# A change to a kernel

A Trainium2 kernel in raw Bass. Each change is traced through the code before it is run; then its result is given, and at the end why.

## The inputs

From the reference program:

~~~python
kernel_name = 'mk_sandwich_d2_jaxref_r4_eda5b8'
~~~

The reference program's inputs, by name, type and shape:

~~~text
L0_attn_x: float32 [8, 512, 256]
L0_attn_Wq: float32 [256, 1024]
L0_attn_Wk: float32 [256, 1024]
L0_attn_Wv: float32 [256, 1024]
L0_attn_Wo: float32 [1024, 256]
L0_attn_bo: float32 [256]
L0_ffn_weight: float32 [256, 256]
L0_ffn_disha: float32 [64, 256]
L1_attn_Wq: float32 [256, 256]
L1_attn_bq: float32 [256]
L1_attn_Wk: float32 [2, 256, 256]
L1_attn_bk: float32 [2, 256]
L1_attn_Wv: float32 [2, 256, 256]
L1_attn_bv: float32 [2, 256]
L1_attn_Wo: float32 [256, 256]
L1_attn_bo: float32 [256]
L1_attn_ln_g: float32 [256]
L1_attn_ln_b: float32 [256]
L1_ffn_wg: float32 [64, 256]
L1_ffn_shared_w1: float32 [1536, 256]
L1_ffn_shared_w2: float32 [256, 768]
L1_ffn_expert_w1: float32 [64, 1536, 256]
L1_ffn_expert_w2: float32 [64, 256, 768]
~~~

## The kernel

This version passes the check below. Parts that the changes do not touch are left out, as marked.

~~~python
from contextlib import ExitStack
import concourse.bass as bass
from concourse import mybir
from concourse.alu_op_type import AluOpType as ALU
ACT = mybir.ActivationFunctionType
AX = mybir.AxisListType.X
F32, BF16, U32 = mybir.dt.float32, mybir.dt.bfloat16, mybir.dt.uint32
P = 128
B, N, D = 8, 512, 256
T = N // P
C = D // P
H, DH = 16, 64
HP = H // 2
INNER = H * DH
L1H = 16
L1N = 1024
KS = 2
NE, TOPK, FFN, CAP = 64, 8, 768, 160
FC = FFN // P
CAPR = CAP - P
GROUP = P // CAPR
RING = 2 * GROUP
SLOTS = NE * CAP
ROW = D + NE + 1
EARLY = 5
LATE = B - EARLY
EPS_LN = 1e-5
EPS_F32 = 2.0 ** -23
MASKED = 1e33
LOWEST = -3e38
W1C = 2 * FFN * C
EWC = W1C + FC * D
ATT_STEPS, POST_STEPS = 19, 178
RSQRT_GUESS = float(0x5F3759DF)
def slope(h):
    return 1.0 / (2.0 ** (8.0 / H)) ** (h + 1)
def at(i, per, n):
    reg, k = i
    return k * per + n if reg is None else reg * per + (k * per + n)
def nth(j, k):
    return (None if j is None else RING * j, k)
def group(j, k, per):
    return at((None if j is None else RING // GROUP * j, k // GROUP), per, per)
def before(i):
    return (i[0], i[1] - 1)
def after(i):
    return (i[0], i[1] + 1)
def index(i):
    reg, k = i
    return k if reg is None else reg + k
def bass_sandwich(nc, x, wq, wk, wv, wo, bo, ffn_w, ffn_d, l1_wq, l1_wqT, l1_bq, l1_wk, l1_bk, l1_wv, l1_bv,
                  l1_wo, l1_bo, ln_g, ln_b, wgT, sw, ew, out):
    disp = nc.dram_tensor("disp", [SLOTS, ROW], F32).ap()
    acc = nc.dram_tensor("acc", [B * N + CAP, D], F32).ap()
    x3_d = nc.dram_tensor("x3_d", [B, P, T * D], F32).ap()
    hT_d = nc.dram_tensor("hT_d", [B, P, C * N], F32).ap()
    x_v = x.rearrange("b (t p) d -> b p t d", p=P)
    acc_v = acc[0:B * N].rearrange("(b t p) d -> b p t d", b=B, p=P)
    out_v = out.rearrange("b (t p) d -> b p t d", p=P)
    ctx = ExitStack()
    with ctx:
        def sb(name, shape, dt=F32):
            return ctx.enter_context(nc.sbuf_tensor(name, shape, dt))
        def sem(name):
            return ctx.enter_context(nc.semaphore(name))
        bank = [ctx.enter_context(nc.psum_tensor(f"bank{i}", [P, 512], F32)) for i in range(8)]
        ident = sb("ident", [P, P])
        dist = sb("dist", [P, N])
        tri = sb("tri", [P, P], BF16)
        ones_b = sb("ones_b", [P, P], BF16)
        ones_f = sb("ones_f", [P, P])
        blocks = sb("blocks", [P, P])
        ebase = sb("ebase", [P, NE])
        big_w = sb("big_w", [P, 2 * EWC])
        wq_s, wk_s, wv_s = (big_w[:, j * C * INNER:(j + 1) * C * INNER].rearrange("p (c f) -> p c f", c=C)
                            for j in range(3))
        wo_s = big_w[:, 3 * C * INNER:3 * C * INNER + HP * D].rearrange("p (h d) -> p h d", h=HP)
        bo_b = sb("bo_b", [P, D])
        weff = sb("weff", [P, C, D])
        disha2 = sb("disha2", [P, D])
        a_q = sb("a_q", [P, C, D])
        a_k = sb("a_k", [P, KS, C, D])
        a_v = sb("a_v", [P, KS, C, D])
        bq_c = sb("bq_c", [P, C])
        bk_c = sb("bk_c", [P, KS, C])
# ... lines 86 to 112 left out
        stats_a, stats_p = (sb(f"stats{i}", [P, T, 6]) for i in range(2))
        mv_a, mv_p = (sb(f"mv{i}", [P, T, 2]) for i in range(2))
        vare_a, vare_p = (sb(f"vare{i}", [P, T]) for i in range(2))
        rstd_a, rstd_p = (sb(f"rstd{i}", [P, T]) for i in range(2))
        newton_a, newton_p = (sb(f"newton{i}", [P, T]) for i in range(2))
        gram = sb("gram", [P, C, D + 4])
# ... lines 119 to 160 left out
        def chunks(x_):
            return x_[:].rearrange("p t d -> p (t d)").rearrange("p (c n) -> p c n", c=C)
# ... lines 163 to 165 left out
        RB = len(hT_early)
# ... lines 167 to 172 left out
        post_loaded, setup_made, zeros_made = sem("post_loaded"), sem("setup_made"), sem("zeros_made")
        ident_made, scales_made, setup_dve, setup_pe, ready = (
            sem("ident_made"), sem("scales_made"), sem("setup_dve"), sem("setup_pe"), sem("ready"))
        xs_loaded, xs_used, x1_loaded, x1_used = sem("xs_loaded"), sem("xs_used"), sem("x1_loaded"), sem("x1_used")
        att_order, x_normed = sem("att_order"), sem("x_normed")
# ... lines 178 to 211 left out
        ROUNDS = 3
        R_FFN, R_L1O, R_MOE = range(ROUNDS)
        NORMS = 4
        N_FFN, N_L1, N_L1O, N_MOE = range(NORMS)
        ROWS = 6
        PA, PB = 6, 7
        S_BANKS = 0, 1, 3
        RING_BANKS = 4, 5
        SENDS = -(-T * TOPK // (HP - 1))
        TENSOR_AT = {(3, "b"): ("ffn_T",), (3, "q"): ("ffn",), (4, "k"): ("gram",), (4, "e"): ("t1",),
                     (5, "q"): ("state",), (5, "e"): ("rows",), (6, "k"): ("l1o_T",), (6, "e"): ("l1wo",),
                     (0, "k"): ("moe_T",), (0, "e"): ("logits",)}
        SCALAR_AT = {(3, "b"): ("ffn_T",), (4, "k"): ("gram",), (6, "k"): ("l1o_T",), (0, "k"): ("moe_T",),
                     (0, "e"): ("gates",)}
        VECTOR_AT = {(0, "C"): ("gates1", "gates2", "slots"), (1, "A"): ("wo_norm",), (1, "B"): ("x1_sum",),
# ... lines 227 to 229 left out
        X_AT = {(4, "B"): "means", (5, "B"): "rsqrt", (6, "B"): "scale"}
        RING_AT = {(7, "b"): (("X", 0), ("X", 1)), (7, "k"): (("V", 0), ("V", 1)), (0, "e"): (("V", 2), ("V", 3)),
                   (1, "b"): (("V", 4),), (2, "b"): (("V", 5),), (3, "k"): (("V", 6),), (4, "b"): (("V", 7),),
                   (5, "b"): (("L", 0), ("L", 1)), (5, "k"): (("Q", 0), ("Q", 1))}
        EARLY_RING = (("X", 0), ("X", 1), ("V", 0), ("V", 1), ("V", 2), ("V", 3))
        def ring_units(g, slot, post, following):
            units = RING_AT.get((g, slot), ())
            return [u for u in units if (post or u[0] not in "LQ") and
                    (following or not (u[0] == "X" or u[0] == "V" and u[1] < T))]
        def ring_numbers(post, following):
            order = []
            for g in (*range(1, HP), 0):
                order += ring_units(g, "b", post, following)
                order += [("T", g, 0, u) for u in range(3)]
                order += ring_units(g, "q", post, following)
                order += [("T", g, 1, u) for u in range(3)]
                order += ring_units(g, "k", post, following)
                order += [("O", g)]
                order += ring_units(g, "e", post, following)
            return {key: n for n, key in enumerate(order)}
        RING_FIRST, RING_LOOP, RING_LAST = (
            ring_numbers(False, True), ring_numbers(True, True), ring_numbers(True, False))
        RING_UNITS = len(RING_LOOP)
        RING_START = len(EARLY_RING) + len(RING_FIRST) - RING_UNITS
        assert RING_UNITS % 2 == 0 and RING_START % 2 == 0 and len(EARLY_RING) % 2 == 0
        def ring_number(a, key):
            if a == "early":
                return EARLY_RING.index(key)
            if a[0] is None and a[1] == 0:
                return len(EARLY_RING) + RING_FIRST[key]
            return RING_START + (RING_LAST if a[0] is None and a[1] == B - 1 else RING_LOOP)[key]
        def ring_count(a, key, back=0):
            n = ring_number(a, key) + 1 - back
            return n if a == "early" or (a[0] is None and a[1] == 0) else at(a, RING_UNITS, n)
        def ring_bank(a, key):
            return bank[RING_BANKS[ring_number(a, key) % 2]]
        def step_pairs(a, g, following):
            now = (a, g) if g else following and (following, 0)
            prev = (a, g - 1) if g else (a, HP - 1)
            if 0 < g < HP - 1:
                nxt = (a, g + 1)
            else:
                nxt = following and (following, 0 if g else 1)
            return now, prev, nxt
        def t_unit(a, n):
            g = n // 2 + 1
            return (a, ("T", g % HP, n % 2, 2))
        steps = [(i, f) for i in range(EARLY) for f in range(FC + 1)]
        CHAIN = ["wo_sum", "unit", "wo_norm", "unit", "x1_sum", "unit", "x1_norm", "unit", "ffn_T", "unit", "ffn",
# ... lines 279 to 283 left out
        COLS = [(t + 1) * P for t in range(T)]
        S_UNITS = [[(3, 0)], [(2, 0), (0, 3 * P)], [(1, 0)]]
        P_AT = {3: 0, 2: 512, 0: 896, 1: 1024}
        T_UNITS = [[(0, 0)], [(1, 0), (3, 384)], [(2, 0)]]
        T_AT = {0: 0, 1: 512, 3: 896, 2: 1024}
        T_BASE = [0, 512, 1024]
        T_COLS = [512, 512, 256]
        OUT_AFTER = 2
        FINISH_ORDER = [0, EARLY, 1, 2, EARLY + 1, 3, 4]
        HALVES = (0, 2), (2, 4)
        block = ctx.enter_context(nc.Block())
        N_POST = 12 + 4 * KS
        N_ZEROS = 2 + LATE + 2
        N_MADE = 18
# ... lines 298 to 320 left out
            def load_xs(a):
                sp.wait_ge(xs_used, at(a, 1, 0))
                sp.dma_start(xs[:], x_v[index(a)]).then_inc(xs_loaded, 16)
# ... lines 324 to 335 left out
            def batch_out(p):
                sp.wait_ge(x3_ready, at(p, 1, 1))
                sp.dma_start(x3_d[index(p)], x2[:].rearrange("p t d -> p (t d)")).then_inc(batch_stores, 16)
                sp.wait_ge(xTp_ready, at(p, C * ROUNDS, C * ROUNDS))
                sp.dma_start(hT_d[index(p)], hT[:].rearrange("p c n -> p (c n)")).then_inc(batch_stores, 16)
                sp.wait_ge(batch_stores, at(p, 32, 32))
                sp.sem_inc(stored, 1)
            def next_x(a, p):
                sp.wait_ge(x1_used, at(p, 1, 1))
                sp.dma_start(x1[:], x_v[index(a)]).then_inc(x1_loaded, 16)
# ... lines 346 to 350 left out
            def load_early(n):
                sp.dma_start(hT_early[n % RB], hT_d[n].rearrange("p (c n) -> p c n", c=C)
                             ).then_inc(early_loaded[n % RB], 16)
            def load_w1(e, s):
                sp.dma_start(ew_s[:, s, 0:W1C], ew[e][:, 0:W1C]).then_inc(w1_loaded[s], 16)
            def load_w2(e, s):
                sp.dma_start(ew_s[:, s, W1C:EWC], ew[e][:, W1C:EWC]).then_inc(w2_loaded[s], 16)
# ... lines 358 to 378 left out
            def load_rows(e, s):
                sp.dma_start(xb[:, s], disp_e[e][0:P]).then_inc(xb_loaded[s], 16)
            def load_remainders(j, k):
                for r in range(GROUP):
                    sp.dma_start(xbr[r * CAPR:(r + 1) * CAPR], disp_e[index(nth(j, k + r))][P:CAP]
                                 ).then_inc(xbr_loaded, 16)
                g = index((None if j is None else RING // GROUP * j, k // GROUP))
                with nc.allow_non_contiguous_dma(reason="the remainders' token column"):
                    sp.dma_start(token_f[:], disp_g[g][P:CAP, :, D + NE:ROW]).then_inc(xbr_loaded, 16)
# ... lines 388 to 415 left out
            def store_out(b, tiles):
                t0, t1 = tiles
                sp.dma_start(out_v[b][:, t0:t1], acc_f[:, b, t0:t1]).then_inc(out_stored, 16)
            sp.wait_ge(ebo_free, NE + RING)
            for b in FINISH_ORDER + [B - 1]:
                sp.dma_start(acc_f[:, b], acc_v[b]).then_inc(sums_loaded[b], 16)
                if b < B - 1:
                    sp.dma_start(x3_f[b], x3_d[b].rearrange("p (t d) -> p t d", d=D)).then_inc(sums_loaded[b], 16)
            for n, b in enumerate(FINISH_ORDER):
                sp.wait_ge(f_made, n + 1)
                store_out(b, (0, T))
            for n, tiles in enumerate(HALVES):
                sp.wait_ge(f_last, n + 1)
                store_out(B - 1, tiles)
            sp.wait_ge(out_stored, 16 * (len(FINISH_ORDER) + len(HALVES)))
        @block.gpsimd
        def _(pool):
            g = nc.gpsimd
            g.memset(ident[:], 0.0).then_inc(ident_made, 1)
            pool.wait_ge(ident_made, 1)
            g.affine_select(out=ident[:], in_=ident[:], compare_op=ALU.not_equal, fill=1.0, base=0,
                            pattern=[[-1, P]], channel_multiplier=1).then_inc(ident_made, 1)
            g.memset(ones_b[:], 1.0).then_inc(setup_made, 1)
            g.memset(ones_f[:], 1.0).then_inc(setup_made, 1)
            g.memset(blocks[:], 2.0 ** -20 * (1024.0 / L1N) ** 2).then_inc(setup_made, 1)
            g.memset(tri[:], 1.0).then_inc(setup_made, 1)
            g.memset(cum[:], 0.0).then_inc(setup_made, 1)
            g.memset(qpad[:], 0.0).then_inc(setup_made, 1)
            g.memset(xn[:], 1.0).then_inc(setup_made, 1)
            g.memset(y[:], 0.0).then_inc(setup_made, 1)
            g.memset(send[:], 0.0).then_inc(setup_made, 1)
            g.memset(slot[:], SLOTS).then_inc(setup_made, 1)
            g.iota(dist[:], pattern=[[1, N]], base=P - N, channel_multiplier=-1,
                   allow_small_or_imprecise_dtypes=True).then_inc(setup_made, 1)
            g.iota(ebase[:], pattern=[[-CAP, NE]], base=SLOTS, channel_multiplier=0,
                   allow_small_or_imprecise_dtypes=True).then_inc(setup_made, 1)
            g.iota(token[:], pattern=[[P, T]], base=0, channel_multiplier=1,
                   allow_small_or_imprecise_dtypes=True).then_inc(setup_made, 1)
            pool.wait_ge(setup_made, N_MADE - 5)
            g.iota(send[:, :, D + NE], pattern=[[P, T]], base=B * N, channel_multiplier=1,
                   allow_small_or_imprecise_dtypes=True).then_inc(setup_made, 1)
            g.affine_select(out=tri[:], in_=tri[:], compare_op=ALU.is_gt, fill=0.0, base=0,
                            pattern=[[1, P]], channel_multiplier=-1).then_inc(setup_made, 1)
            g.affine_select(out=dist[:], in_=dist[:], compare_op=ALU.is_ge, fill=MASKED, base=N - P,
                            pattern=[[-1, N]], channel_multiplier=1).then_inc(setup_made, 1)
            blk = blocks[:].rearrange("p (h e) -> p h e", e=D // L1H)
            g.affine_select(out=blk, in_=blk, compare_op=ALU.is_ge, fill=0.0, base=0,
                            pattern=[[-(D // L1H), P // (D // L1H)], [0, D // L1H]],
                            channel_multiplier=1).then_inc(setup_made, 1)
            pool.wait_ge(setup_made, N_MADE - 1)
            g.affine_select(out=blk, in_=blk, compare_op=ALU.is_ge, fill=0.0, base=D // L1H - 1,
                            pattern=[[D // L1H, P // (D // L1H)], [0, D // L1H]],
                            channel_multiplier=-1).then_inc(setup_made, 1)
            pool.sem_inc(slot_ready, 1)
            def normalise(a, n):
                pool.wait_ge(exped, at(a, H * T, (n + 1) * T))
                pool.wait_ge(rsum_ready, at(a, H, n + 1))
                for t in range(T):
                    pr = prob[:, n % 4, P_AT[t]:P_AT[t] + COLS[t]]
                    i = g.tensor_tensor(pr, pr, rsum[:, n, t:t + 1].to_broadcast([P, COLS[t]]), ALU.mult)
                i.then_inc(probs, 1)
            def send_rows(t, k):
                g.indirect_dma_start(out=disp, out_offset=bass.IndirectOffsetOnAxis(ap=slot[:, t, k:k + 1], axis=0),
                                     in_=send[:, t, :], in_offset=None, bounds_check=SLOTS - 1,
                                     oob_is_err=False).then_inc(dispatched, 16)
            def sent(r):
                pool.wait_ge(dispatched, at(r, 16 * T * TOPK, 16 * T * TOPK))
                pool.sem_inc(rows_sent, 1)
            def slots_wait(r):
                pool.wait_ge(slot_ready, at(r, 1, 1))
                pool.sem_inc(pool_passed, 1)
            for n in range(H):
                normalise((None, 0), n)
            for n in range(2):
                normalise((None, 1), n)
            pool.wait_ge(zeros_made, 16 * N_ZEROS)
            def iteration(a, r, following):
                slots_wait(r)
                for g in range(1, HP):
                    for s in range(2):
                        normalise(a, 2 * g + s)
                    for j in range((g - 1) * SENDS, min(g * SENDS, T * TOPK)):
                        send_rows(j // TOPK, j % TOPK)
                sent(r)
                if following is not None:
                    for n in range(2):
                        normalise(following, n)
            with pool.Fori(0, B - 2) as b:
                iteration((b, 1), (b, 0), (b, 2))
            iteration((None, B - 1), (None, B - 2), None)
            for r in range(B - 1, B + 1):
                slots_wait((None, r))
                for j in range(T * TOPK):
                    send_rows(j // TOPK, j % TOPK)
                sent((None, r))
            for i in range(RB):
                pool.wait_ge(early_stored[i], 32 if i == 0 else 16)
            pool.sem_inc(ebo_free, RING)
            with pool.Fori(0, NE // RING) as j:
                for s in range(RING):
                    e = nth(j, s)
                    rows, half = slice(s % GROUP * CAPR, (s % GROUP + 1) * CAPR), s // GROUP
                    if s % GROUP == 0:
                        pool.wait_ge(ebr_ready, group(j, s, 1))
                    pool.wait_ge(ebo_ready, at(e, 1, 1))
                    pool.sem_inc(pool_passed, 1)
                    for src, idx in ((ebo[:, s], token_e[:, s:s + 1]), (ebr[rows, half], token_r[:, s:s + 1])):
                        g.indirect_dma_start(out=acc, out_offset=bass.IndirectOffsetOnAxis(ap=idx, axis=0),
                                             in_=src, in_offset=None, bounds_check=B * N + CAP - 1,
                                             compute_op=ALU.add).then_inc(added, 16)
                    pool.wait_ge(added, at(e, 32, 32))
                    pool.sem_inc(ebo_free, 1)
            for n, b in enumerate(FINISH_ORDER):
                pool.wait_ge(f_scaled, (n + 1) * T)
                pool.wait_ge(sums_loaded[b], 32)
                g.tensor_tensor(acc_f[:, b], acc_f[:, b], x3_f[b], ALU.add).then_inc(f_made, 1)
        @block.scalar
        def _(act):
            a = nc.scalar
            def a_copy(dst, src):
                return a.activation(dst, src, ACT.Copy)
            def q_evac(i, hp):
                act.wait_ge(q_psum, at(i, HP, hp + 1))
                for s in range(2):
                    half = slice(s * DH, (s + 1) * DH)
                    a.activation(qpad[half, hp % 2, s], bank[2][half], ACT.Copy,
                                 scale=qscale[half, hp:hp + 1]).then_inc(q_ready, 1)
            def exps(i, n):
                act.wait_ge(max_ready, at(i, H, n + 1))
                for t in (3, 2, 0, 1):
                    at_t = slice(P_AT[t], P_AT[t] + COLS[t])
                    a.activation(prob[:, n % 4, at_t], prob[:, n % 4, at_t], ACT.Exp, bias=negmax[:, n, t:t + 1],
                                 scale=slope(n), accum_out=psumm[:, n, t:t + 1]).then_inc(exped, 1)
            def probs_out(a_, g, s, u):
                key = ("T", g, s, u)
                act.wait_ge(ring_psum, ring_count(a_, key))
                a_copy(pT[:, s, T_BASE[u]:T_BASE[u] + T_COLS[u]],
                       ring_bank(a_, key)[:, 0:T_COLS[u]]).then_inc(ring_ready, 1)
            def out_evac(a_, g, hp):
                act.wait_ge(ring_psum, ring_count(a_, ("O", g)))
                a_copy(oT[:, hp], ring_bank(a_, ("O", g))[:]).then_inc(ring_ready, 1)
            def ring_evac(a_, key):
                kind, m = key
                src = ring_bank(a_, key)[:]
                act.wait_ge(ring_psum, ring_count(a_, key))
                if kind == "X":
                    a_copy(xT[:, m], src).then_inc(ring_ready, 1)
                elif kind == "V":
                    a_copy(v_s[:, m % T, m // T * 512:(m // T + 1) * 512], src).then_inc(ring_ready, 1)
                elif kind == "L":
                    a_copy(xTp[:, m], src).then_inc(ring_ready, 1)
                else:
                    a.activation(qTp[:, m], src, ACT.Identity, bias=bq_c[:, m:m + 1]).then_inc(ring_ready, 1)
            def xT_evac(p, r, dst):
                for c in range(C):
                    act.wait_ge(transposed, at(p, C * ROUNDS, r * C + c + 1))
                    a_copy(dst[:, c], bank[PA + c][:]).then_inc(xTp_ready, 1)
# ... lines 573 to 593 left out
            def extras(a_, g, slot, p, following):
                if p is not None:
                    for part in SCALAR_AT.get((g, slot), ()):
                        post(p, part)
                for key in ring_units(g, slot, p is not None, following is not None):
                    ring_evac(a_, key)
# ... lines 600 to 631 left out
            for g in (*range(1, HP), 0):
                step(first, g, None, (None, 1))
                if g == 4:
                    act.wait_ge(post_loaded, 16 * N_POST)
                    for c in range(C):
                        a.activation(lnb_b[:, c], ones_f[:], ACT.Copy, scale=lnb_c[:, c:c + 1]).then_inc(setup_pe, 1)
            act.wait_ge(ready, 1)
            with act.Fori(0, B - 2) as b:
# ... lines 640 to 643 left out
            def shared_silu(i, f):
                act.wait_ge(sh_psum, at(i, 2 * FC, 2 * f + 1))
                if f >= 2:
                    act.wait_ge(sact_ready, at(i, FC, f - 1))
                a.activation(sil[:, f % 2], bank[2 * (f % 2)][:], ACT.Silu).then_inc(ssil_ready, 1)
# ... lines 649 to 671 left out
                else:
                    post(last, part)
            def silu(e, half):
                act.wait_ge(h_psum, at(e, 4, 2 * half + 1))
                a.activation(sil[:, half, 0:3 * CAP], bank[2 * half][:, 0:3 * CAP], ACT.Silu).then_inc(sil_ready, 1)
            def rows_back(j, k):
                e, s = nth(j, k), k % RING
                act.wait_ge(ebo_psum, at(e, 1, 1))
                act.wait_ge(ebo_free, at(e, 1, 1))
                act.wait_ge(tags_ready, at(e, 2, 2))
                a.activation(ebo[:, s], bank[5][:, 0:D], ACT.Copy, scale=gate_e[:, s:s + 1]).then_inc(ebo_ready, 1)
                if s % GROUP == GROUP - 1:
                    half = s // GROUP
                    act.wait_ge(rtags_ready, group(j, k, GROUP + 1))
                    a.activation(ebr[:, half], bank[5][:, D:2 * D], ACT.Copy,
                                 scale=gate_r[:, half:half + 1]).then_inc(ebr_ready, 1)
            for half in range(2):
                silu((None, 0), half)
            with act.Fori(0, NE // RING - 1) as j:
                for k in range(RING):
                    silu(nth(j, k + 1), 0)
                    rows_back(j, k)
                    silu(nth(j, k + 1), 1)
            for k in range(NE - RING, NE - 1):
                silu((None, k + 1), 0)
                rows_back(None, k)
                silu((None, k + 1), 1)
            rows_back(None, NE - 1)
            for n in range(LATE):
                for f in range(FC):
                    shared_silu((None, n + EARLY), f)
        @block.vector
        def _(dve):
            v = nc.vector
            def fixed():
                dve.sem_inc(passed, 1)
            def means(did, in_order, src, stats, mv, vare, tiles=(0, T)):
                t0, t1 = tiles
                for t in range(t0, t1):
                    did(v.bn_stats(stats[:, t, :], src(t)))
                in_order()
                fixed()
                for t in range(t0, t1):
                    did(v.bn_aggr(mv[:, t, :], stats[:, t, :]))
                in_order()
                did(v.tensor_scalar(vare[:, t0:t1], mv[:, t0:t1, 1], EPS_LN, None, ALU.add))
                in_order()
            def rsqrt(did, in_order, vare, rstd, newton, tiles=(0, T)):
                r_, n_, v_ = (x_[:, tiles[0]:tiles[1]] for x_ in (rstd, newton, vare))
                did(v.tensor_scalar(r_.bitcast(U32), v_.bitcast(U32), -0.5, RSQRT_GUESS, ALU.mult, ALU.add))
                for _ in range(3):
                    in_order()
                    did(v.tensor_tensor(n_, r_, r_, ALU.mult))
                    in_order()
                    did(v.scalar_tensor_tensor(out=n_, in0=n_, scalar=-0.5, in1=v_, op0=ALU.mult, op1=ALU.mult))
                    in_order()
                    did(v.scalar_tensor_tensor(out=r_, in0=n_, scalar=1.5, in1=r_, op0=ALU.add, op1=ALU.mult))
                in_order()
            def x_norm(i, part):
                def did(ins):
                    x_count[0] += 1
                    return ins.then_inc(att_order, 1)
                def in_order():
                    dve.wait_ge(att_order, at(i, ATT_STEPS, x_count[0]))
                if part == "means":
                    x_count[0] = 0
                    dve.wait_ge(xs_loaded, at(i, 16, 16))
                    means(did, in_order, lambda t: xs[:, t, :], stats_a, mv_a, vare_a)
                elif part == "rsqrt":
                    rsqrt(did, in_order, vare_a, rstd_a, newton_a)
                    assert x_count[0] == ATT_STEPS, x_count[0]
                else:
                    if i[0] is not None or i[1] > 1:
                        dve.wait_ge(ring_psum, ring_count(before(before(i)), ("X", 1)))
                    elif i[1] == 1:
                        dve.wait_ge(ring_psum, ring_count("early", ("X", 1)))
                    for t in range(T):
                        v.tensor_scalar(xa[:, t], xs[:, t, :], mv_a[:, t, 0:1], rstd_a[:, t:t + 1], ALU.subtract,
                                        ALU.mult).then_inc(x_normed, 1)
                    dve.wait_ge(x_normed, at(i, T, T))
                    dve.sem_inc(xs_used, 1)
            x_count = [0]
            def k_evac(i, hp):
                dve.wait_ge(k_psum, at(i, HP, hp + 1))
                v.tensor_copy(kT[:, hp % 2], bank[2][:]).then_inc(k_ready, 1)
            def bias_and_max(i, n):
                if i[0] is not None or i[1] or n >= 4:
                    dve.wait_ge(ring_psum, ring_count(*t_unit(i if n >= 4 else before(i), n - 4)))
                for u, unit in enumerate(S_UNITS):
                    dve.wait_ge(scores, at(i, 3 * H, 3 * n + u + 1))
                    fixed()
                    for t, col in unit:
                        v.tensor_tensor_reduce(
                            out=prob[:, n % 4, P_AT[t]:P_AT[t] + COLS[t]],
                            in0=bank[S_BANKS[u]][:, col:col + COLS[t]], in1=dist[:, N - COLS[t]:N],
                            scale=1.0, scalar=LOWEST, op0=ALU.subtract, op1=ALU.max,
                            accum_out=rawmax[:, n, t:t + 1]).then_inc(biased, 1)
                dve.wait_ge(biased, at(i, H * T, (n + 1) * T))
                v.tensor_scalar(negmax[:, n], rawmax[:, n], -slope(n), None, ALU.mult).then_inc(max_ready, 1)
            def reciprocals(i, n):
                dve.wait_ge(exped, at(i, H * T, (n + 1) * T))
                v.reciprocal(rsum[:, n, :], psumm[:, n, :]).then_inc(rsum_ready, 1)
            count = [0]
            def post(p, part):
                def did(ins):
                    count[0] += 1
                    return ins.then_inc(post_order, 1)
                def in_order():
                    dve.wait_ge(post_order, at(p, POST_STEPS, count[0]))
                def scale(dst, src, signal=None):
                    for t in range(T):
                        ins = v.tensor_scalar(dst(t), src(t), mv_p[:, t, 0:1], rstd_p[:, t:t + 1], ALU.subtract,
                                              ALU.mult)
                        if signal is None:
                            did(ins)
                        else:
                            ins.then_inc(signal, 1)
                    if signal is None:
                        in_order()
                def xn_t(t):
                    return xn[:, t, 0:D]
                def y_t(t):
                    return y[:, t, :]
                def rows(t):
                    return bank[PA + t // 2][:, (t % 2) * D:(t % 2 + 1) * D]
                def whole(x_):
                    return x_[:].rearrange("p t d -> p (t d)")
                def add_bias(j, bias):
                    return did(v.tensor_tensor(y[:, 2 * j:2 * j + 2],
                                               bank[PA + j][:].rearrange("p (t d) -> p t d", d=D),
                                               bias[:].rearrange("p (a d) -> p a d", a=1).to_broadcast([P, 2, D]),
                                               ALU.add))
                def per_tile(x_, n):
                    return x_[:].rearrange("p (t a) -> p t a", a=1).to_broadcast([P, T, n])
                def sums(src):
                    means(did, in_order, src, stats_p, mv_p, vare_p)
                def norm(dst, src, signal=None):
                    rsqrt(did, in_order, vare_p, rstd_p, newton_p)
                    scale(dst, src, signal)
                if part == "wo_sum":
# ... lines 812 to 819 left out
                elif part == "x1_sum":
                    dve.wait_ge(x1_loaded, at(p, 16, 16))
                    did(v.tensor_tensor(whole(x1), whole(x1), whole(y), ALU.add))
                    in_order()
                    sums(lambda t: x1[:, t, :])
# ... lines 825 to 831 left out
                elif part == "x2_sum":
                    dve.wait_ge(stored, at(p, 1, 1))
                    v.tensor_tensor(whole(x2), whole(x1), whole(y), ALU.add).then_inc(x1_used, 1)
                    dve.wait_ge(x1_used, at(p, 1, 1))
                    sums(lambda t: x2[:, t, :])
                elif part == "x2_norm":
                    norm(xn_t, lambda t: x2[:, t, :], normed)
                elif part == "t1":
                    for k in range(KS):
                        dve.wait_ge(t1_psum, at(p, KS, k + 1))
                        for m in range(C):
                            v.scalar_tensor_tensor(out=t1[:, k, m], in0=bv_b[:, k], scalar=gram[:, m, D:D + 1],
                                                   in1=bank[PA + k][:, m * D:(m + 1) * D], op0=ALU.mult,
                                                   op1=ALU.add).then_inc(t1_ready, 1)
                elif part == "state":
                    dve.wait_ge(state_psum, at(p, 2, 2))
                    did(v.scalar_tensor_tensor(out=u_b[:], in0=bv_b[:], scalar=float(N),
                                               in1=bank[PB][:].rearrange("p (k d) -> p k d", k=KS), op0=ALU.mult,
                                               op1=ALU.add))
                    in_order()
                    for k in range(KS):
                        for c in range(C):
                            did(v.scalar_tensor_tensor(
                                out=st[:, k, c], in0=u_b[:, k, c * P:(c + 1) * P], scalar=bk_c[:, k, c:c + 1],
                                in1=bank[PA][:, (k * C + c) * P:(k * C + c + 1) * P], op0=ALU.mult, op1=ALU.add))
                    in_order()
                    did(v.tensor_tensor(st[:, 0], st[:, 0],
                                        blocks[:].rearrange("p (a e) -> p a e", a=1).to_broadcast([P, C, P]),
                                        ALU.mult))
                    in_order()
                    v.tensor_tensor(sbd[:], st[:, 0], st[:, 1], ALU.mult).then_inc(sbd_ready, 1)
                elif part == "l1_sum":
                    dve.wait_ge(rows_psum, at(p, ROWS, 4))
# ... lines 865 to 876 left out
                elif part == "x3_sum":
                    v.tensor_tensor(whole(x2), whole(x2), whole(y), ALU.add).then_inc(x3_ready, 1)
                    dve.wait_ge(x3_ready, at(p, 1, 1))
                    sums(lambda t: x2[:, t, :])
                elif part == "x3_norm":
                    rsqrt(did, in_order, vare_p, rstd_p, newton_p)
                    dve.wait_ge(rows_sent, at(p, 1, 1))
                    scale(lambda t: hn[:, t], lambda t: x2[:, t, :], normed)
                elif part == "gates1":
# ... lines 886 to 888 left out
                    in_order()
                    v.tensor_scalar(nlmax[:], nlmax[:], -1.0, None, ALU.mult).then_inc(lmax_ready, 1)
                elif part == "gates2":
                    dve.wait_ge(lexp_ready, at(p, T, T))
                    did(v.reciprocal(rlsum[:], lsum[:]))
                    in_order()
                    did(v.tensor_tensor(gates[:], lexp[:], per_tile(rlsum, NE), ALU.mult))
                    in_order()
                    fixed()
# ... lines 898 to 905 left out
                    did(v.tensor_scalar(sel[:], rest[:], -1.0, None, ALU.is_equal))
                    did(v.tensor_reduce(den[:], top8[:], AX, ALU.add))
                    in_order()
                    did(v.tensor_scalar(den[:], den[:], EPS_F32, None, ALU.max))
                    in_order()
                    did(v.reciprocal(den[:], den[:]))
                    did(v.tensor_tensor(wdense, gates[:], sel[:], ALU.mult))
                    did(v.tensor_copy(send[:, :, D + NE], token[:]))
                    in_order()
                    did(v.tensor_tensor(wdense, wdense, per_tile(den, NE), ALU.mult))
                    did(v.tensor_scalar(token[:], token[:], float(N), None, ALU.add))
                elif part == "slots":
                    dve.wait_ge(rank_psum, at(p, 1, 1))
                    rank = bank[PB][:, T * NE:2 * T * NE].rearrange("p (t e) -> p t e", e=NE)
                    v.scalar_tensor_tensor(out=valid[:], in0=rank, scalar=float(CAP), in1=sel[:],
                                           op0=ALU.is_lt, op1=ALU.mult).then_inc(ranks_read, 1)
                    v.tensor_tensor(key[:], ebase[:].rearrange("p (a e) -> p a e", a=1).to_broadcast([P, T, NE]), rank,
                                    ALU.subtract).then_inc(ranks_read, 1)
                    did(v.tensor_reduce(cum_add[:], sel[:].rearrange("p t e -> p e t"), AX, ALU.add))
                    dve.wait_ge(ranks_read, at(p, 2, 2))
                    did(v.tensor_tensor(key[:], key[:], valid[:], ALU.mult))
                    in_order()
                    did(v.tensor_tensor(cum[:], cum[:], cum_add[:], ALU.add))
                    in_order()
                    fixed()
                    for t in range(T):
                        v.max(key8[:, t], key[:, t]).then_inc(key8_ready, 1)
                    dve.wait_ge(key8_ready, at(p, T, T))
                    v.tensor_scalar(slot[:], key8[:], -1.0, float(SLOTS), ALU.mult, ALU.add).then_inc(slot_ready, 1)
                    assert count[0] == POST_STEPS, count[0]
            def extras(g, at_slot, p, following):
                if p is not None:
                    for part in VECTOR_AT.get((g, at_slot), ()):
                        post(p, part)
                if following is not None and (g, at_slot) in X_AT:
                    x_norm(following, X_AT[g, at_slot])
# ... lines 942 to 969 left out
            def setup(ins):
                made[0] += 1
                ins.then_inc(setup_dve, 1)
            made = [0]
            for g in (*range(1, HP), 0):
                step(first, g, None, (None, 1))
                if g == 3:
                    dve.wait_ge(post_loaded, 16 * N_POST)
                    for c in range(C):
                        diag = slice(c * P, (c + 1) * P)
                        setup(v.tensor_tensor(weff[:, c], weff[:, c], disha2[:], ALU.add))
                        setup(v.tensor_tensor(a_q[:, c, diag], a_q[:, c, diag], ident[:], ALU.add))
                        setup(v.tensor_scalar(l1wo_s[:, c], l1wo_raw[:, c], lng_c[:, c:c + 1], None, ALU.mult))
                elif g == 4:
                    for c in range(C):
                        diag = slice(c * P, (c + 1) * P)
                        for k in range(KS):
                            setup(v.tensor_tensor(a_k[:, k, c, diag], a_k[:, k, c, diag], ident[:], ALU.add))
                            setup(v.tensor_tensor(a_v[:, k, c, diag], a_v[:, k, c, diag], ident[:], ALU.add))
                elif g == 7:
                    dve.wait_ge(setup_pe, C + 1)
                    setup(v.tensor_tensor(l1bo_b[:], l1bo_b[:], bank[PA][:, 0:D], ALU.add))
                    dve.wait_ge(setup_dve, made[0])
                    dve.sem_inc(ready, 1)
# ... lines 994 to 1001 left out
            def gate(i, f):
                dve.wait_ge(ssil_ready, at(i, FC, f + 1))
                dve.wait_ge(sh_psum, at(i, 2 * FC, 2 * f + 2))
                v.tensor_tensor(act_s[:, f], sil[:, f % 2], bank[2 * (f % 2) + 1][:], ALU.mult).then_inc(sact_ready, 1)
            done = 0
            for part in CHAIN:
# ... lines 1008 to 1014 left out
            def rows_in(e):
                dve.wait_ge(xb_psum, at(e, 1, 1))
                v.tensor_copy(xbT[:, :, CAPR:CAP], bank[6][:, 0:C * P].rearrange("p (c n) -> p c n", c=C)
                              ).then_inc(xbT_ready, 1)
                v.tensor_copy(xbT[:, :, 0:CAPR], xr_psum[:, :, e[1] % GROUP]).then_inc(xbT_ready, 1)
            def gate_column(src, e):
                return src[:, bass.ds(index((e[0], e[1] + D)), 1)]
            def tags(e):
                s = e[1] % RING
                dve.wait_ge(ebo_free, at(e, 1, 1))
                v.tensor_copy(token_e[:, s:s + 1], xb[:, s % 2, D + NE:ROW]).then_inc(tags_ready, 1)
                v.tensor_copy(gate_e[:, s:s + 1], gate_column(xb[:, s % 2], e)).then_inc(tags_ready, 1)
            def remainder_tags(e):
                half = e[1] % RING // GROUP
                dve.wait_ge(ebo_free, at(e, 1, GROUP))
                v.tensor_copy(token_r[:, half * GROUP:(half + 1) * GROUP], token_f[:].rearrange("p r a -> p (r a)")
                              ).then_inc(rtags_ready, 1)
                for r in range(GROUP):
                    rows = slice(r * CAPR, (r + 1) * CAPR)
                    v.tensor_copy(gate_r[rows, half:half + 1], gate_column(xbr[rows], (e[0], e[1] + r))
                                  ).then_inc(rtags_ready, 1)
            def expert(e, last=False):
                first = e[1] % GROUP * CAPR
                for half in range(2):
                    dve.wait_ge(sil_ready, at(e, 2, half + 1))
                    dve.wait_ge(h_psum, at(e, 4, 2 * half + 2))
                    v.tensor_tensor(act_e[:, 3 * half:3 * half + 3].rearrange("p f n -> p (f n)"),
                                    sil[:, half, 0:3 * CAP], bank[2 * half + 1][:, 0:3 * CAP],
                                    ALU.mult).then_inc(act_ready, 1)
                if not last:
                    rows_in((e[0], e[1] + 1))
# ... lines 1046 to 1060 left out
            def f_did(ins):
                f_count[0] += 1
                return ins.then_inc(f_order, 1)
            def f_in_order():
                dve.wait_ge(f_order, f_count[0])
            def sums(b, tiles=(0, T)):
                rows, t0, t1 = acc_f[:, b], tiles[0], tiles[1]
                dve.wait_ge(sums_loaded[b], 32 if b < B - 1 else 16)
                if b >= EARLY:
                    for j in range(t0 // 2, t1 // 2):
                        dve.wait_ge(sout_psum, 2 * b + j + 1)
                        f_did(v.tensor_tensor(rows[:, 2 * j:2 * j + 2], rows[:, 2 * j:2 * j + 2],
                                              bank[4 + 2 * ((b - EARLY) % 2) + j][:].rearrange("p (t d) -> p t d", d=D),
                                              ALU.add))
                    f_in_order()
                    if t1 == T:
                        dve.sem_inc(sout_free, 1)
                means(f_did, f_in_order, lambda t: rows[:, t], stats_p, mv_p, vare_p, tiles)
            def scaled(b, tiles=(0, T)):
                rows = acc_f[:, b]
                rsqrt(f_did, f_in_order, vare_p, rstd_p, newton_p, tiles)
                for t in range(*tiles):
                    ins = v.tensor_scalar(rows[:, t], rows[:, t], mv_p[:, t, 0:1], rstd_p[:, t:t + 1], ALU.subtract,
                                          ALU.mult)
                    if b < B - 1:
                        ins.then_inc(f_scaled, 1)
                    else:
                        f_did(ins)
            def finish_last(tiles):
                sums(B - 1, tiles)
                scaled(B - 1, tiles)
                f_in_order()
                t = slice(*tiles)
                v.tensor_tensor(acc_f[:, B - 1, t], acc_f[:, B - 1, t], x3_f[B - 1][:, t], ALU.add).then_inc(f_last, 1)
            dve.sem_inc(sout_free, 2)
            for n in range(LATE):
# ... lines 1097 to 1108 left out
        def _(pe):
            mm = nc.tensor.matmul
            def ring_free(a, key):
                if a != "early" or ring_number(a, key) >= 2:
                    pe.wait_ge(ring_ready, ring_count(a, key, 2))
            def x_transposes(a, key, i):
                c = key[1]
                pe.wait_ge(x_normed, at(i, T, T))
                ring_free(a, key)
                for t in range(T):
                    ins = nc.tensor.transpose(ring_bank(a, key)[:, t * P:(t + 1) * P], xa[:, t, c * P:(c + 1) * P],
                                              ident[:])
                ins.then_inc(ring_psum, 1)
            def values(a, key):
                m = key[1]
                ring_free(a, key)
                for c in range(C):
                    ins = mm(ring_bank(a, key)[:], xT[:, c, m % T * P:(m % T + 1) * P],
                             wv_s[:, c, m // T * 512:(m // T + 1) * 512], start=(c == 0), stop=(c == C - 1))
                ins.then_inc(ring_psum, 1)
            def queries(i, hp):
                if i[0] is not None or i[1] or hp:
                    pe.wait_ge(k_ready, at(i, HP, hp))
                for c in range(C):
                    ins = mm(bank[2][:], wq_s[:, c, hp * P:(hp + 1) * P], xT[:, c], start=(c == 0), stop=(c == C - 1))
                ins.then_inc(q_psum, 1)
            def keys(i, hp):
                pe.wait_ge(q_ready, at(i, 2 * HP, 2 * hp + 2))
                for c in range(C):
                    ins = mm(bank[2][:], wk_s[:, c, hp * P:(hp + 1) * P], xT[:, c], start=(c == 0), stop=(c == C - 1))
                ins.then_inc(k_psum, 1)
            def head_scores(i, n, u):
                hp, s = n // 2, n % 2
                if u == 0 and s == 0:
                    pe.wait_ge(k_ready, at(i, HP, hp + 1))
                if i[0] is not None or i[1] or n:
                    pe.wait_ge(biased, at(i, H * T, (n - 1) * T + (1, 3, 4)[u]))
                for t, col in S_UNITS[u]:
                    ins = mm(bank[S_BANKS[u]][:, col:col + COLS[t]], qpad[:, hp % 2, s, t * P:(t + 1) * P],
                             kT[:, hp % 2, 0:COLS[t]], start=True, stop=True, skip_group_check=True)
                ins.then_inc(scores, 1)
            def head_transposes(a, g, i, n, u):
                key = ("T", g, n % 2, u)
                if u == 0:
                    pe.wait_ge(probs, at(i, H, n + 1))
                ring_free(a, key)
                for j, col in T_UNITS[u]:
                    for t in range(j, T):
                        ins = nc.tensor.transpose(ring_bank(a, key)[:, col + (t - j) * P:col + (t - j + 1) * P],
                                                  prob[:, n % 4, P_AT[t] + j * P:P_AT[t] + (j + 1) * P], ident[:])
                ins.then_inc(ring_psum, 1)
# ... lines 1160 to 1172 left out
            def rows_out(lhs, rhs, chunks, signal, tiles=range(T)):
                for t in tiles:
                    for c in range(chunks):
                        ins = mm(bank[PA + t // 2][:, (t % 2) * D:(t % 2 + 1) * D], lhs[:, c, t * P:(t + 1) * P],
                                 rhs(c), start=(c == 0), stop=(c == chunks - 1), skip_group_check=True)
                    if t % 2:
                        ins.then_inc(signal, 1)
            def leave(tiles):
                rows_out(oT, lambda c: wo_s[:, c], HP, wo_psum, tiles)
            def transposes(p, r, n, src):
                pe.wait_ge(normed, at(p, NORMS * T, (n + 1) * T))
                for c in range(C):
                    for t in range(T):
                        ins = nc.tensor.transpose(bank[PA + c][:, t * P:(t + 1) * P], src[:, t, c * P:(c + 1) * P],
                                                  ident[:])
                    ins.then_inc(transposed, 1)
            def xT_wait(p, r):
                pe.wait_ge(xTp_ready, at(p, C * ROUNDS, (r + 1) * C))
            def l1_transposes(dst, c):
                for t in range(T):
                    ins = nc.tensor.transpose(dst[:, t * P:(t + 1) * P], xn[:, t, c * P:(c + 1) * P], ident[:])
                return ins
            def l1_queries(dst, m):
                for c in range(C):
                    ins = mm(dst[:], a_q[:, c, m * P:(m + 1) * P], xTp[:, c], start=(c == 0), stop=(c == C - 1))
                return ins
# ... lines 1199 to 1281 left out
            def extras(a, g, slot, p, following):
                for key in ring_units(g, slot, p is not None, following is not None):
                    ring_unit(a, key, p, following)
                if p is not None:
                    for part in TENSOR_AT.get((g, slot), ()):
                        if part == "rows":
                            pe.wait_ge(ring_ready, ring_count(a, ("Q", 1)))
                        post(p, part)
# ... lines 1290 to 1342 left out
            for g in (*range(1, HP), 0):
                if g == 6:
                    pe.wait_ge(setup_pe, C)
                    for c in range(C):
                        ins = mm(bank[PA][:, 0:D], lnb_b[:, c], l1wo_raw[:, c], start=(c == 0), stop=(c == C - 1))
                    ins.then_inc(setup_pe, 1)
                if g == 0:
                    pe.wait_ge(ready, 1)
# ... lines 1351 to 1358 left out
            def shared_hidden(i, f, rows):
                if f >= 2:
                    pe.wait_ge(sact_ready, at(i, FC, f - 1))
                for part in (1, 0):
                    for c in range(C):
                        ins = mm(bank[2 * (f % 2) + 1 - part][:],
                                 sw1[:, c, (part * FC + f) * P:(part * FC + f + 1) * P], rows[:, c],
                                 start=(c == 0), stop=(c == C - 1))
                    ins.then_inc(sh_psum, 1)
            def shared_out(i, first_bank):
                pe.wait_ge(sact_ready, at(i, FC, FC))
                for t in range(T):
                    for f in range(FC):
                        ins = mm(bank[first_bank + t // 2][:, (t % 2) * D:(t % 2 + 1) * D],
                                 act_s[:, f, t * P:(t + 1) * P], sw2[:, f], start=(f == 0), stop=(f == FC - 1),
                                 skip_group_check=True)
                    if t % 2:
                        ins.then_inc(sout_psum, 1)
# ... lines 1377 to 1406 left out
            def slot_loads(e):
                return at((e[0], e[1] - e[1] % 2), 8, 16)
            def rows_in(e):
                s, r = e[1] % 2, e[1] % GROUP
                if r == 0:
                    pe.wait_ge(xbr_loaded, at((e[0], e[1] - r), 16 * (GROUP + 1) // GROUP, 16 * (GROUP + 1)))
                    for c in range(C):
                        nc.tensor.transpose(bank[6][:, (C + c) * P:(C + c + 1) * P], xbr[:, c * P:(c + 1) * P],
                                            ident[:])
                pe.wait_ge(xb_loaded[s], slot_loads(e))
                for c in range(C):
                    i = nc.tensor.transpose(bank[6][:, c * P:(c + 1) * P], xb[:, s, c * P:(c + 1) * P], ident[:])
                i.then_inc(xb_psum, 1)
            def rows_back(e):
                r = e[1] % GROUP
                pe.wait_ge(eo_ready, at(e, 2, 2))
                for c in range(C):
                    i = nc.tensor.transpose(bank[5][:, c * P:(c + 1) * P], eo[:, c, (r + 1) * CAPR:(r + 1) * CAPR + P], ident[:])
                if r == GROUP - 1:
                    for c in range(C):
                        i = nc.tensor.transpose(bank[5][:, D + c * P:D + (c + 1) * P], eo[:, c, 0:P], ident[:])
                i.then_inc(ebo_psum, 1)
# ... lines 1429 to 1469 left out
_NAMES = ["x", "wq", "wk", "wv", "wo", "bo", "ffn_w", "ffn_d", "l1_wq", "l1_wqT", "l1_bq", "l1_wk", "l1_bk", "l1_wv",
          "l1_bv", "l1_wo", "l1_bo", "ln_g", "ln_b", "wgT", "sw", "ew"]
def _gated_weights(np, w1, w2):
    lead = w1.shape[:-2]
    a = np.swapaxes(w1, -1, -2).reshape(*lead, C, P, 2 * FFN)
    b = np.swapaxes(w2, -1, -2).reshape(*lead, FC, P, D)
    a = np.swapaxes(a, -3, -2).reshape(*lead, P, W1C)
    b = np.swapaxes(b, -3, -2).reshape(*lead, P, FC * D)
    return np.concatenate([a, b], axis=-1)
def kernel(**inputs):
# ... lines 1480 to 1491 left out
    for name, a in zip(_NAMES, laid):
        arrays[name] = np.ascontiguousarray(a)
        args.append(nc.dram_tensor(name, a.shape, mybir.dt.from_np(a.dtype), kind="ExternalInput").ap())
    out = nc.dram_tensor("out", [B, N, D], F32, kind="ExternalOutput").ap()
# ... lines 1496 to 1499 left out
~~~

## The check

Each version is built for the chip and then run in the instruction-level simulator with its race detector on. The run must end, and the outputs must be finite and agree with the reference within bounds. A version can fail by a data race, a semaphore race, a deadlock, NaN or inf, wrong values, a read of memory that it has not written, or a refusal by the build. The simulator fills memory that was never written with NaN and refuses most reads of bytes that still belong to an earlier tile.

## Change 1, to the kernel above

~~~diff
--- before.py
+++ after.py
@@ -467,6 +467,7 @@
                             pattern=[[D // L1H, P // (D // L1H)], [0, D // L1H]],
                             channel_multiplier=-1).then_inc(setup_made, 1)
             pool.sem_inc(slot_ready, 1)
+            g.tensor_scalar(rstd_p[:], mv_p[:, :, 1], EPS_LN, None, ALU.add).then_inc(setup_pe, 1)
             def normalise(a, n):
                 pool.wait_ge(exped, at(a, H * T, (n + 1) * T))
                 pool.wait_ge(rsum_ready, at(a, H, n + 1))
~~~

### Trace

1. The diff has one hunk, on the Pool queue. After `pool.sem_inc(slot_ready, 1)` and before `normalise` is defined it adds one `g.tensor_scalar`. It reads `mv_p[:, :, 1]`, writes `rstd_p[:]`, adds `EPS_LN` and increments `setup_pe` by 1. No wait is added and no block is removed. No allocation changes.

2. Is the operand form legal? `mv_p` is `[P, T, 2]` in F32, so `mv_p[:, :, 1]` is `[128, 4]` with a step of 2 elements. `rstd_p` is `[P, T]`, so the shapes agree. Both come from `sb`, which calls `nc.sbuf_tensor`. The Trainium skill's page on PSUM bars GpSimd from PSUM, but no PSUM operand is present here. DVE uses the same form in `v.tensor_scalar(vare[:, t0:t1], mv[:, t0:t1, 1], EPS_LN, None, ALU.add)`. Nothing in the operands points to a refusal.

3. Who writes `mv_p` first? The printed writer is `did(v.bn_aggr(mv[:, t, :], stats[:, t, :]))` inside `means`, with `mv_p` passed by the `sums` helpers inside `post` and in the finish. `x_norm` passes `mv_a`, a different tensor of its own name, so its early call for batch 0 does not fill `mv_p`.

4. When does `post` first run on DVE? `extras` calls it under `if p is not None`. The first attention round is `step(first, g, None, (None, 1))` for g = 1..7 and 0, so p is None throughout. Its setup branches at g = 3, 4 and 7 write `weff`, `a_q`, `l1wo_s`, `a_k`, `a_v` and `l1bo_b`, not `mv_p`. The first `mv_p` write therefore belongs to the post of batch 0, during attention of batch 1 or later.

5. Where does the new instruction sit on Pool? Before it come the memsets of `ident`, `ones_b`, `ones_f`, `blocks`, `tri`, `cum`, `qpad`, `xn`, `y`, `send` and `slot`, then the iotas and selects. None touches `mv_p` or `rstd_p`. The last wait in front is `pool.wait_ge(setup_made, N_MADE - 1)`, which covers setup instructions only. The first `normalise((None, 0), 0)` comes after it, so Pool reaches the new line before it has normalised a single head.

6. Could a later batch's post still get ahead? Post of batch 0 follows attention of batch 0, whose `head_transposes` wait on `probs`. Pool issues those increments after the new line. So on every schedule the read is issued before the printed producer can run. The omitted lines of `post` and `step` cannot reverse this for p None. Some of DVE's setup and the declarations are partly unseen, but no printed line initialises `mv_p`.

7. What does the read return? All 128 partitions by 4 elements were never written, so the simulator holds NaN there, and the check names such a read as a fault. The result in `rstd_p` would be NaN too. Does that NaN reach an output? `rsqrt` starts with a write of `r_` from `v_`, so `rstd_p` is overwritten before `scale` uses it. The value is dead, yet the read itself remains.

8. What does the extra increment do? `setup_pe` has C = 2. In the printed code ACT adds 2, one for each `lnb_b` chunk after g == 4. PE waits with `pe.wait_ge(setup_pe, C)` at g == 6, then adds 1 on its last matmul. DVE waits with `dve.wait_ge(setup_pe, C + 1)` at g == 7. With Pool's 1 in place, PE's threshold 2 is met after the first ACT activation, so this wait alone no longer shows that `lnb_b[:, 1]` is written. DVE's threshold 3 is met by Pool plus both ACT increments, so this wait alone no longer covers PE's matmuls into `bank[PA][:, 0:D]`. Different increments can meet both waits. This is a genuine semaphore race.

9. Does it deadlock? The semaphore only rises sooner, so no `wait_ge` is starved. That suspicion closes.

10. Ranking: the unwritten read happens in Pool's setup, long before the PE wait at g == 6, and it happens on every schedule. The `setup_pe` race comes later in the run, at g == 6 and g == 7. NaN as such stays inside a dead value. The forecast is a failure, met first as a read of memory that was never written, with the semaphore race as the next candidate.

Verdict before the run: it reads memory that it has not written, or goes out of bounds (chance of passing: 2 in 100).

### Result

The version read memory that it had not written, or went out of bounds.

~~~text
RuntimeError: Attempt to read data for sbuf tensor mv1 (id: 52) accessed memory that's uninitialized
~~~

## Trying a fix

Step 7 found it: `mv1` is `mv_p`, the second tensor of `mv{i}`, read by the new Pool line before any write. The repair must fill it and order that fill first. Step 8's early `setup_pe` thresholds need one more count each.

~~~diff
--- before.py
+++ after.py
@@ -295,5 +295,5 @@
         N_POST = 12 + 4 * KS
         N_ZEROS = 2 + LATE + 2
-        N_MADE = 18
+        N_MADE = 19
         @block.sync
         def _(sp):
@@ -446,4 +446,5 @@
             g.memset(send[:], 0.0).then_inc(setup_made, 1)
             g.memset(slot[:], SLOTS).then_inc(setup_made, 1)
+            g.memset(mv_p[:], 0.0).then_inc(setup_made, 1)
             g.iota(dist[:], pattern=[[1, N]], base=P - N, channel_multiplier=-1,
                    allow_small_or_imprecise_dtypes=True).then_inc(setup_made, 1)
@@ -989,5 +990,5 @@
                             setup(v.tensor_tensor(a_v[:, k, c, diag], a_v[:, k, c, diag], ident[:], ALU.add))
                 elif g == 7:
-                    dve.wait_ge(setup_pe, C + 1)
+                    dve.wait_ge(setup_pe, C + 2)
                     setup(v.tensor_tensor(l1bo_b[:], l1bo_b[:], bank[PA][:, 0:D], ALU.add))
                     dve.wait_ge(setup_dve, made[0])
@@ -1344,5 +1345,5 @@
             for g in (*range(1, HP), 0):
                 if g == 6:
-                    pe.wait_ge(setup_pe, C)
+                    pe.wait_ge(setup_pe, C + 1)
                     for c in range(C):
                         ins = mm(bank[PA][:, 0:D], lnb_b[:, c], l1wo_raw[:, c], start=(c == 0), stop=(c == C - 1))
~~~

The memset makes 14 increments before the wait for `N_MADE - 5`, so the read finds zeros. PE now counts both ACT increments and Pool's, and DVE adds PE's. DVE's wait at g == 7 also orders Pool's read and write before `post` reuses `mv_p` and `rstd_p`. The main risk is a left-out wait that uses a literal count for `setup_made` or another count of `setup_pe`; the eight bytes of operands per tile add no allocation. A pass is likely. Chance of passing: 90 in 100.

The patched version passed the check.

The run confirms that the read and the whole program pass with these four edits together; the patched version was not run on a chip. No hunk was tested alone, so the two raised thresholds are not proven by it. The patch cures the fault and keeps the Pool instruction. It adds a memset, and PE and DVE now also await Pool. The other waits on `setup_made` are in left-out lines, so that they count with `N_MADE` rests on the passing run alone.

## Why change 1 failed

The deciding rule, that unwritten bytes may as a rule not be read, comes from the check. Before the change, DVE's `bn_aggr` came before every printed read of `mv_p`, and `setup_pe` had no increment from Pool.

For the read itself only the checker objects, since its result is dead. The extra `setup_pe` increment is a separate fault in the counting: Pool's increment now counts toward both thresholds, so these two waits no longer guard what they were written for. It could hurt a chip (not run) where no other wait orders the accesses, and the lines of `step` that would show this are left out. The Trainium skill's page on PSUM says that a TensorE write and a VectorE access to one bank and quadrant at once collide.

The trace in hindsight. The forecast was right. Steps 3 to 6 decided it: `mv_p` has its own name, `post` is skipped while p is `None`, and Pool issues the read before its first `normalise`. Recounted: C = 256 / 128 = 2; ACT adds 2 and PE adds 1 to `setup_pe`, so Pool's extra 1 lets the thresholds 2 and 3 be met early, as step 8 says. Step 8 goes too far with "Different increments can meet both waits" and "a genuine semaphore race". Pool's increment comes before its first `probs`, which PE's transposes and then ACT's `probs_out` await, so it appears to come before both of ACT's. The wait for 2 then counts Pool's increment and ACT's first, and ACT's second is ordered after these; the wait for 3 counts all three, and PE's increment is ordered after them. An uncounted increment ordered after the counted ones is safe for the count. What remains is a possible data race on `lnb_b` or `bank[PA]`, and whether other waits exclude it depends on left-out lines. The first run stopped at the read, so no message showed either race. The patched version counts the extra increment: PE waits for 3 and DVE for 4, the full totals at those points. `setup_made` likewise goes from 18 to 19, with 14 increments before Pool's first wait on it. Step 6 notes that parts of `post` and `step` are left out; the message settles that nothing had filled `mv_p` by then.

To carry over. When an instruction is added to a setup section, find the first write of each operand that it reads, on every engine, and check that it is ordered before the new read. Recount every threshold of the semaphore it increments, even when its result is dead.
